# A change to a kernel

A Trainium2 kernel in raw Bass. Each change is traced through the code before it is run; then its result is given, and at the end why.

## The inputs

From the reference program:

~~~python
kernel_name = 'mk_adaln_attn_ffn_d1_seqx_r8_a2a8ef'
~~~

The reference program's inputs, by name, type and shape:

~~~text
x: float32 [64, 32, 512]
itok_B_0_15: int32 [64]
itok_B_2_6: int32 [64]
L0_cond_weights: float32 [16, 32, 32]
L0_attn_qkv_w: float32 [12288, 512]
L0_attn_out_w: float32 [512, 4096]
L0_attn_gate_w: float32 [4096, 512]
L0_attn_norm_w: float32 [4096]
L0_cond2_W_gate: float32 [1376, 512]
L0_cond2_W_up: float32 [1376, 512]
L0_cond2_W_down: float32 [512, 1376]
L0_cond2_A_gate: float32 [1, 16, 16, 512]
L0_cond2_B_gate: float32 [1, 16, 1376, 16]
L0_cond2_A_up: float32 [1, 16, 16, 512]
L0_cond2_B_up: float32 [1, 16, 1376, 16]
L0_cond2_A_down: float32 [1, 16, 16, 1376]
L0_cond2_B_down: float32 [1, 16, 512, 16]
L0_ffn_weight_real: float32 [512, 512]
L0_ffn_bias: float32 [512]
~~~

## The kernel

This version passes the check below. Parts that the changes do not touch are left out, as marked.

~~~python
from contextlib import ExitStack
import numpy as np
import concourse.bass as bass
from concourse import mybir
F32 = mybir.dt.float32
F32R = mybir.dt.float32r
I32 = mybir.dt.int32
U32 = mybir.dt.uint32
ALU = mybir.AluOpType
ACT = mybir.ActivationFunctionType
P = 128
BATCH, SEQ, HID = 64, 32, 512
TOK = BATCH * SEQ
KH = HID // P
NT = 512
NC = TOK // NT
TILES = TOK // P
TPC = NT // P
# ... lines 19 to 25 stand in the diff
HD = HEADS * D
# ... lines 27 to 39 stand in the diff
def ck(c):
# ... lines 41 to 48 stand in the diff
        def sb(name, shape, dt=F32, scope=ctx):
            return scope.enter_context(nc.sbuf_tensor(name, shape, dt))
        banks = [ctx.enter_context(nc.psum_tensor(f"bank{n}", [P, NT], F32)) for n in range(8)]
        bank_q, bank_k, bank_g, bank_v, bank_s, bank_o, bank_x0, bank_x1 = banks
# ... lines 53 to 68 stand in the diff
        aidx = sb("aidx", [P, NG], U32)
        ones = sb("ones", [P, P])
        ident = sb("ident", [P, P])
        bias_sb = sb("bias_sb", [P, KH])
        alpha = sb("alpha", [P, KH])
        att = ExitStack()
# ... lines 75 to 87 left out
        qt = sb("qt", [P, NT], F32, att)
        kt = sb("kt", [P, NT], F32, att)
        vt = sb("vt", [P, TILES, 2 * D], F32, att)
        tg = sb("tg", [P, NT], F32, att)
        sq = sb("sq", [P, NT], F32, att)
        t1 = sb("t1", [P, NT], F32, att)
        go_hi = sb("go_hi", [P, NT], F32R, att)
# ... lines 95 to 124 stand in the diff
        ld_w = [sem(f"ld_w{p}") for p in range(4)]
        ld_v = sem("ld_v")
        ld_m = [sem(f"ld_m{p}") for p in range(2)]
        idx_done, mixw_zero, mixw_done = sem("idx_done"), sem("mixw_zero"), sem("mixw_done")
        mix_done, mix_hi, mix_lo = sem("mix_done"), sem("mix_hi"), sem("mix_lo")
        acc_zero = sem("acc_zero")
        wh_done, wl_done, vh_done, vl_done = sem("wh_done"), sem("wl_done"), sem("vh_done"), sem("vl_done")
        q_done, k_done, g_done, v_done = sem("q_done"), sem("k_done"), sem("g_done"), sem("v_done")
        s_done, o_done, out_done = sem("s_done"), sem("o_done"), sem("out_done")
        q_sil, k_sil, v_sil, g_tanh, sq_done = sem("q_sil"), sem("k_sil"), sem("v_sil"), sem("g_tanh"), sem("sq_done")
        s_masked, t1_done, goh_done, go_done = sem("s_masked"), sem("t1_done"), sem("goh_done"), sem("go_done")
# ... lines 136 to 153 stand in the diff
        def bank_mix(n):
            return banks[n] if n < KH else [bank_o, bank_x0, bank_x1][(n - KH) % 3]
        x_tiles = acc[:, :, :].rearrange("p k (a n) -> p (k a) n", n=HID)
        def three(pe, dst, w_h, w_l, x_h, x_l, first, last):
            pe.matmul(dst, w_h, x_h, start=first, stop=False)
            pe.matmul(dst, w_h, x_l, start=False, stop=False)
            return pe.matmul(dst, w_l, x_h, start=False, stop=last)
        block = ctx.enter_context(nc.Block())
        @block.sync
        def _(sp):
            sp.dma_start(cidx[:, :], cond_idx).then_inc(ld_small, 16)
            sp.dma_start(const[:, :], consts).then_inc(ld_small, 16)
            def load_x(c):
                at = slice(c * TPC, (c + 1) * TPC)
                sp.dma_start(x_tiles[:, at, :], x_tok[:, at, :]).then_inc(ld_x[c], 16)
            load_x(0)
            sp.dma_start(raw_v[:, :, :], v_w[0]).then_inc(ld_v, 16)
            for p in range(4):
                sp.dma_start(raw[:, p, :], head_w[0, p]).then_inc(ld_w[p], 16)
# ... lines 173 to 179 stand in the diff
            def load_head(n):
                for p in range(4):
                    sp.wait_ge(wl_done, 4 * n + p - 3)
                    sp.dma_start(raw[:, p, :], head_w[bass.ds(n, 1), p].rearrange("a p n -> p (a n)")
                                 ).then_inc(ld_w[p], 16)
            load_head(1)
            with sp.Fori(1, HEADS // 2) as m:
                sp.wait_ge(vl_done, 2 * m)
                sp.dma_start(raw_v[:, :, :], v_w[bass.ds(m, 1)].rearrange("a p k n -> p (a k) n")
                             ).then_inc(ld_v, 16)
                load_head(2 * m)
                load_head(2 * m + 1)
            sp.wait_ge(out_acc, 4 * LAST)
# ... lines 193 to 209 stand in the diff
                sp.dma_start(out[o, :, ck(c)], res[:, n % 4, :]).then_inc(stored[n % 4], 16)
            for r in range(4):
                sp.wait_ge(stored[r], 16 * NC * KH // 4)
        @block.gpsimd
        def _(pool):
            pool.wait_ge(idx_done, 1)
            for t in range(TILES):
                pool.indirect_dma_start(gath[:, t, :], None, cond_w,
                                        bass.IndirectOffsetOnAxis(ap=gidx[:, t:t + 1], axis=0)
                                        ).then_inc(ld_gath[t // TPC], 16)
            pool.memset(ones[:, :], 1.0).then_inc(ones_set, 1)
            pool.memset(sq_acc[:, :], 0.0).then_inc(acc_zero, 1)
# ... lines 222 to 226 left out
            pool.wait_ge(mix_done, NC * KH)
            for c in range(NC):
                pool.memset(acc[:, :, ck(c)], 0.0).then_inc(acc_zero, 1)
            with pool.Fori(1, HEADS // 2) as m:
# ... lines 231 to 233 left out
            def gather_a(g):
                if g >= 2:
                    pool.wait_ge(at_done, g - 1)
# ... lines 237 to 247 stand in the diff
                                   ALU.subtract).then_inc(x1_lo, 1)
            pool.wait_ge(ridx_done, 3)
            pool.wait_ge(out_acc, 4 * LAST)
            pool.memset(fstep[:, :], 2 * CONDS * RANK).then_inc(fidx_done, 1)
            gather_a(0)
# ... lines 253 to 260 stand in the diff
                    gather_a(2 * c + 3)
            pool.wait_ge(x1_lo, NC)
# ... lines 263 to 282 stand in the diff
                pe.wait_ge(ld_x[c], 16)
                pe.wait_ge(mixw_done, 4 * (c + 1))
                for k in range(KH):
# ... lines 286 to 288 left out
                    for t in range(TPC):
                        mm = pe.matmul(bank_mix(n)[:, col(t)], x_tiles[:, c * TPC + t, col(k)],
                                       mixw[:, c * TPC + t, :], start=True, stop=True)
                    mm.then_inc(mix_done, 1)
            def project(par, part, c, dst, done):
                for k in range(KH):
                    mm = three(pe, dst[:, :], w_hi[par][:, part, col(k)], w_lo[par][:, part, col(k)],
                               hx_hi[:, k, ck(c)], hx_lo[:, k, ck(c)], k == 0, k == KH - 1)
                mm.then_inc(done, 1)
            def project_v(c, half):
                for t in range(2 * half, 2 * half + 2):
                    at = col(c * TPC + t)
                    for k in range(KH):
                        mm = three(pe, bank_v[:, col(t % 2, 2 * D)], hx_hi[:, k, at], hx_lo[:, k, at],
                                   v_hi[:, k, :], v_lo[:, k, :], k == 0, k == KH - 1)
                mm.then_inc(v_done, 1)
            def attend(u, v, par, c):
                pe.wait_ge(s_masked, u + 1)
                pe.wait_ge(v_sil, 2 * v)
                wait(pe, t1_done, u)
                wait(pe, sq_done, u)
                for t in range(TPC):
                    mm = pe.matmul(bank_o[:, col(t)], vt[:, c * TPC + t, col(par)], sm[:, col(t)],
# ... lines 312 to 321 left out
            def unit(i, j):
                u, c, par, h, m = 8 * i + j, j % 4, j // 4 % 2, 2 * i + j // 4, i + j // 8
                bc, bpar, bh, bm = (j - 1) % 4, (j - 1) // 4 % 2, 2 * i + (j - 1) // 4, i + (j - 1) // 8
# ... lines 325 to 354 left out
                for t in range(TPC):
                    mm = pe.matmul(bank_s[:, col(t)], kt[:, col(t)], qt[:, col(t)], start=True, stop=True)
# ... lines 357 to 365 left out
            pe.wait_ge(mix_lo, NC * KH)
# ... lines 367 to 370 left out
            def sum_squares(c):
                pe.wait_ge(sq_added, LAST + c + 1)
                wait(pe, ms_done, c)
# ... lines 374 to 380 left out
            attend(UNITS - 1, 4 * (HEADS // 2), 1, NC - 1)
            def transpose_a(g):
                pe.wait_ge(ld_ag[g % 2], 16 * (g // 2) + 16)
                wait(pe, at_copied, 2 * g)
                for m in range(2):
                    for k in range(KH):
                        mm = pe.transpose(banks[m][:, col(k)], ag[:, g % 2, col(KH * m + k)], ident[:, :])
# ... lines 388 to 394 stand in the diff
            for g in range(NG):
                if g == 2:
                    for n in range(4):
                        project_out(UNITS - 1, 1, n)
                    sum_squares(NC - 1)
                if g + 1 < NG:
                    transpose_a(g + 1)
                pe.wait_ge(at_copied, 2 * g + 2)
                pe.wait_ge(x1_done, g // GPC + 1)
                if g >= 2:
                    pe.wait_ge(rank_masked, g - 1)
                for m in range(2):
                    for k in range(KH):
# ... lines 408 to 487 stand in the diff
                    n = KH * c + o
                    if n >= 4:
                        pe.wait_ge(res_act, n - 3)
                    for k in range(KH):
                        pe.matmul(banks[4 + n % 4][:, :], sgn[:, k, col(o)], y_hi[:, c % 2, k, :],
                                  start=(k == 0), stop=False)
                        mm = pe.matmul(banks[4 + n % 4][:, :], sgn[:, k, col(o)], y_lo[:, c % 2, k, :],
# ... lines 495 to 501 stand in the diff
        @block.scalar
        def _(act):
            def head_hi(n, p, par):
                act.wait_ge(ld_w[p], 16 * n + 16)
                act.activation(w_hi[par][:, p, :], raw[:, p, :], ACT.Copy).then_inc(wh_done, 1)
            def v_hi_half(m, half):
                if half == 0:
                    act.wait_ge(ld_v, 16 * m + 16)
                at = slice(2 * half, 2 * half + 2)
                act.activation(v_hi[:, at, :], raw_v[:, at, :], ACT.Copy).then_inc(vh_done, 1)
# ... lines 512 to 516 left out
            def silu_v(u_v, c, half):
                act.wait_ge(v_done, 2 * u_v + half + 1)
                act.activation(vt[:, c * TPC + 2 * half:c * TPC + 2 * half + 2, :],
                               bank_v[:, :].rearrange("p (t n) -> p t n", t=2), ACT.Silu).then_inc(v_sil, 1)
            def square(u):
                act.wait_ge(o_done, u + 1)
                wait(act, sq_added, u)
# ... lines 524 to 560 left out
            def x1_his(c):
                act.wait_ge(x1_done, c + 1)
                act.activation(hx_hi[:, :, ck(c)], acc[:, :, ck(c)], ACT.Copy).then_inc(x1_hi, 1)
# ... lines 564 to 588 left out
            copy_at(7)
            def ffn_hi(f, p, par):
# ... lines 591 to 624 stand in the diff
                    act.wait_ge(y_done, n + 1)
                    if c >= 2 and o == 0:
                        act.wait_ge(lin_done, KH * (c - 1))
                    act.activation(y_hi[:, c % 2, o, :], acc[:, o, ck(c)], ACT.Copy).then_inc(yh_done, 1)
            y_his(0)
            for c in range(NC):
# ... lines 631 to 637 stand in the diff
                    if n >= 4:
                        act.wait_ge(stored[n % 4], 16 * (n // 4))
                    act.activation(res[:, n % 4, :], banks[4 + n % 4][:, :], ACT.Identity,
                                   scale=alpha[:, o:o + 1], bias=bias_sb[:, o:o + 1]).then_inc(res_act, 1)
        @block.vector
        def _(dve):
            dve.wait_ge(ld_small, 32)
            dve.tensor_scalar(gidx[:, :], cidx[:, :], float(SEQ), const[:, 0:1], ALU.mult, ALU.add
                              ).then_inc(idx_done, 1)
            dve.memset(mixw[:, :, :], 0.0).then_inc(mixw_zero, 1)
            def head_lo(n, p, par):
                dve.wait_ge(wh_done, 4 * n + p + 1)
                dve.tensor_tensor(w_lo[par][:, p, :], raw[:, p, :], w_hi[par][:, p, :].bitcast(F32),
                                  ALU.subtract).then_inc(wl_done, 1)
            def v_lo_half(m, half):
                dve.wait_ge(vh_done, 2 * m + half + 1)
                at = slice(2 * half, 2 * half + 2)
                dve.tensor_tensor(v_lo[:, at, :], raw_v[:, at, :], v_hi[:, at, :].bitcast(F32),
                                  ALU.subtract).then_inc(vl_done, 1)
            def mixing_weights(c):
                ts = slice(c * TPC, (c + 1) * TPC)
                dve.wait_ge(ld_gath[c], 16 * TPC)
                for b in range(4):
                    rows = slice(SEQ * b, SEQ * (b + 1))
                    dve.tensor_copy(mixw[rows, ts, rows], gath[rows, ts, :]).then_inc(mixw_done, 1)
# ... lines 663 to 696 left out
            def add_out(u, c, n):
                dve.wait_ge(out_done, 4 * u + n + 1)
                dve.tensor_tensor(acc[:, n, ck(c)], acc[:, n, ck(c)], bank_out[n % 2][:, :], ALU.add
                                  ).then_inc(out_acc, 1)
            def unit(i, j, ahead=True, extra=None):
                u, c, par, h, m = 8 * i + j, j % 4, j // 4 % 2, 2 * i + j // 4, i + j // 8
                bc, bpar = (j - 1) % 4, (j - 1) // 4 % 2
# ... lines 704 to 717 left out
                if j > 0:
                    add_out(u - 1, bc, 2)
                    add_out(u - 1, bc, 3)
            unit(0, 0)
            for c in range(1, NC):
                mix_los(c)
# ... lines 724 to 741 stand in the diff
            def mean(c):
                at = sq_acc[:, ck(c)]
                dve.wait_ge(ss_done, c + 1)
                dve.tensor_scalar(at, bank_v[:, :], 4.0 / HD, EPS, ALU.mult, ALU.add).then_inc(ms_done, 1)
                dve.wait_ge(ms_done, c + 1)
                dve.reciprocal(at, at).then_inc(rec_done, 1)
            def norm(c):
                at = acc[:, :, ck(c)]
                dve.wait_ge(rstd_done, c + 1)
                dve.tensor_tensor(at, at, sq_acc[:, ck(c)].unsqueeze(1).to_broadcast([P, KH, NT]),
                                  ALU.mult).then_inc(nrm_done, 1)
                dve.wait_ge(nrm_done, c + 1)
                dve.wait_ge(ld_xt[c], 16)
# ... lines 755 to 763 stand in the diff
                     extra={6: lambda: norm(0), 7: lambda: norm(1)}.get(j))
                if j in (5, 6):
                    mean(j - 5)
            gate_o(UNITS - 1, 1, NC - 1)
            mask_ranks(0)
            mask_ranks(1)
            for n in range(4):
                add_out(UNITS - 1, NC - 1, n)
            mean(2)
            norm(2)
            mask_ranks(2)
# ... lines 775 to 825 stand in the diff
                    dve.wait_ge(bd_done, n + 1)
                    dve.tensor_tensor(acc[:, o, ck(c)], acc[:, o, ck(c)], bank_bd[n % 2][:, :], ALU.add
# ... lines 828 to 842 stand in the diff
                    dve.wait_ge(yh_done, n + 1)
# ... lines 844 to 849 stand in the diff
                    y_los(c + 1)
                for o in range(KH):
                    n = KH * c + o
                    r = res[:, n % 4, :]
                    dve.wait_ge(res_act, n + 1)
                    dve.tensor_tensor(r, r, hx_hi[:, o, ck(c)].bitcast(F32), ALU.add).then_inc(res_a, 1)
                    dve.wait_ge(res_a, n + 1)
                    dve.tensor_tensor(r, r, hx_lo[:, o, ck(c)].bitcast(F32), ALU.add).then_inc(res_done, 1)
# ... lines 858 to 868 left out
def kernel(**inputs):
# ... lines 870 to 873 left out
    lora = np.asarray(inputs["itok_B_2_6"]).astype(np.int32)
    def chunked(w):
        return np.asarray(w).reshape(-1, KH, P).transpose(2, 1, 0)
# ... lines 877 to 880 left out
    head_w = np.stack([by_head[:, 0].reshape(HEADS, P, HID), by_head[:, 1].reshape(HEADS, P, HID),
                       gate.reshape(HEADS, P, HID), outw], 1)
    v_w = by_head[:, 2].reshape(HEADS // 2, 2, P, KH, D).transpose(0, 2, 3, 1, 4).reshape(
        HEADS // 2, P, KH, 2 * D)
    norm = np.asarray(inputs["L0_attn_norm_w"]).reshape(HEADS, D, 1)
    misc = np.concatenate([decay_masks(), norm], 2)
    def padded(w, axis):
        shape = list(w.shape)
        shape[axis] = FC * P - F
# ... lines 890 to 920 stand in the diff
    nc = bacc.Bacc("TRN2", target_bir_lowering=False, num_devices=1)
    args = {n: nc.dram_tensor(n + "_dram", a.shape, mybir.dt.from_np(a.dtype), kind="ExternalInput").ap()
            for n, a in arrays.items()}
    out = nc.dram_tensor("out_dram", (KH, P, TOK), F32, kind="ExternalOutput").ap()
    build(nc, *args.values(), out)
    r = run_bass_kernel_spmd(nc, [{n + "_dram": a for n, a in arrays.items()}], core_ids=[0])
    got = np.asarray(r.results[0]["out_dram"])
    return got.reshape(HID, TOK).T.reshape(BATCH, SEQ, HID)
~~~

## The check

Each version is built for the chip and then run in the instruction-level simulator with its race detector on. The run must end, and the outputs must be finite and agree with the reference within bounds. A version can fail by a data race, a semaphore race, a deadlock, NaN or inf, wrong values, a read of memory that it has not written, or a refusal by the build. The simulator fills memory that was never written with NaN and refuses most reads of bytes that still belong to an earlier tile.

## Change 1, to the kernel above

~~~diff
--- before.py
+++ after.py
@@ -19,7 +19,6 @@
 BPC = NT // SEQ
 HEADS, D = 32, 128
 CONDS, RANK = 16, 16
-RK = CONDS * RANK // P
 F = 1376
 FC = -(-F // P)
 EPS = 1e-5
@@ -27,13 +26,13 @@
 UNITS = HEADS * NC
 FUNITS = FC * NC
 Q, K, G, O = range(4)
-FOUT = KH + RK
 GB = P // RANK
 GT = GB * SEQ
 NG = TOK // GT
 GPC = NT // GT
 LAST = UNITS - NC
-FW_AT = [0, 512, 1024, 1536, 1792]
+FW_AT = [0, HID, 2 * HID, 3 * HID]
+FP = len(FW_AT) - 1
 def wait(eng, sem, value):
     if not isinstance(value, int) or value > 0:
         eng.wait_ge(sem, value)
@@ -41,8 +40,8 @@
     return slice(c * NT, (c + 1) * NT)
 def col(n, w=P):
     return slice(n * w, (n + 1) * w)
-def build(nc, x_tok, x_t, cond_idx, lora_idx, rank_idx, consts, eye, cond_w, head_w, v_w, misc, a_w,
-          ffn_w, b_w, bdown_w, lin_t, bias, out):
+def build(nc, x_tok, x_t, cond_idx, rank_idx, consts, eye, cond_w, head_w, v_w, misc, a_w,
+          ffn_w, b_w, bdown_w, lin_n, lin_t, bias, out):
     with ExitStack() as ctx:
         def sem(name):
             return ctx.enter_context(nc.semaphore(name))
@@ -53,16 +52,13 @@
         bank_out = [bank_x0, bank_x1]
         bank_rank = [bank_s, bank_g]
         bank_f = [bank_s, bank_o, bank_x0, bank_x1]
-        bank_bd = [bank_g, bank_v]
+        bank_bd = [bank_v, bank_q]
         acc = sb("acc", [P, KH, TOK])
         hx_hi = sb("hx_hi", [P, KH, TOK], F32R)
         hx_lo = sb("hx_lo", [P, KH, TOK], F32R)
         sq_acc = sb("sq_acc", [P, TOK])
-        const = sb("const", [P, 4 + GB])
+        const = sb("const", [P, 2 + GB])
         cidx = sb("cidx", [P, TILES], I32)
-        lidx = sb("lidx", [P, BATCH], I32)
-        lidxf = sb("lidxf", [P, BATCH])
-        lmask = sb("lmask", [P, RK, BATCH])
         ridx = sb("ridx", [P, NG], I32)
         fidx = sb("fidx", [P, 2, NG], U32)
         fstep = sb("fstep", [P, NG], U32)
@@ -95,30 +91,43 @@
         go_lo = sb("go_lo", [P, NT], F32R, att)
         gidx = sb("gidx", [P, TILES], U32, att)
         att.close()
-        lt = sb("lt", [P, 4, TOK])
+        norm_stage = ExitStack()
+        lt = sb("lt", [P, NC, TOK], F32, norm_stage)
         x_c = [lt[:, c, :].rearrange("p (k n) -> p k n", k=KH) for c in range(NC)]
-        fb = [lt[:, 2 + par, :].rearrange("p (g n) -> p g n", g=NG) for par in range(2)]
-        td = sb("td", [P, RK, TOK])
-        ag = td[:, 0, :].rearrange("p (b n) -> p b n", b=2)
-        agt = td[:, 1, :].rearrange("p (b n) -> p b n", b=2)
-        bdw = sb("bdw", [P, RK, HID])
-        lin_tt = sb("lin_tt", [P, KH, HID])
+        rk = lt[:, 0:2, :]
+        ag = sb("ag", [P, 2, 2 * HID], F32, norm_stage)
+        agt = sb("agt", [P, 2, 2 * HID], F32, norm_stage)
+        norm_stage.close()
+        rk_lo = sb("rk_lo", [P, 2, TOK], F32R)
+        rk_hi = sb("rk_hi", [P, 2, TOK], F32R)
+        td = sb("td", [P, TOK])
+        bdg = [sb(f"bdg{n}", [P, GPC, HID]) for n in range(2)]
         ffn = ExitStack()
-        fraw = sb("fraw", [P, FW_AT[-1]], F32, ffn)
-        fa_hi = sb("fa_hi", [P, NT], F32R, ffn)
-        fa_lo = sb("fa_lo", [P, NT], F32R, ffn)
-        fw_hi, fw_lo = [], []
-        for par in range(2):
-            fw_hi.append(sb(f"fw_hi{par}", [P, FW_AT[-1]], F32R, ffn))
-            fw_lo.append(sb(f"fw_lo{par}", [P, FW_AT[-1]], F32R, ffn))
+        fw_hi, fw_lo = [None, None], [None, None]
+        for par in (1, 0):
+            fw_hi[par] = sb(f"fw_hi{par}", [P, FW_AT[-1]], F32R, ffn)
+            fw_lo[par] = sb(f"fw_lo{par}", [P, FW_AT[-1]], F32R, ffn)
+            if par == 1:
+                fraw = sb("fraw", [P, FW_AT[-1]], F32, ffn)
+                fa_hi = sb("fa_hi", [P, NT], F32R, ffn)
+                fa_lo = sb("fa_lo", [P, NT], F32R, ffn)
+        lraw = sb("lraw", [P, 2, GPC, 3 * P], F32, ffn)
+        lb_hi = sb("lb_hi", [P, 2, GPC, 2 * P], F32R, ffn)
+        lb_lo = sb("lb_lo", [P, 2, GPC, 2 * P], F32R, ffn)
+        la_hi = sb("la_hi", [P, 2, GPC * P], F32R, ffn)
+        la_lo = sb("la_lo", [P, 2, GPC * P], F32R, ffn)
         sg = sq_acc[:, 0:NT]
         ft = sq_acc[:, NT:2 * NT]
         ffn.close()
-        y_hi = sb("y_hi", [P, 2, KH, NT], F32R)
-        y_lo = sb("y_lo", [P, 2, KH, NT], F32R)
+        lin_stage = ExitStack()
+        lin_tt = sb("lin_tt", [P, KH, HID], F32, lin_stage)
+        lin_stage.close()
         sgn = sb("sgn", [P, KH, HID], F32R)
-        res = lt[:, 0, :].rearrange("p (r n) -> p r n", r=4)
-        absw = [fraw[:, col(k, HID)] for k in range(KH - 1)] + [sq_acc[:, 2 * NT:2 * NT + HID]]
+        bdg.append(sb("bdg2", [P, GPC, HID]))
+        res = sb("res", [P, 4, NT])
+        y_lo = rk_lo[:, :, :].rearrange("p a (o n) -> p a o n", o=KH)
+        y_hi = rk_hi[:, :, :].rearrange("p a (o n) -> p a o n", o=KH)
+        lin_rows = [fraw[:, col(k, HID)] for k in range(KH - 1)] + [sq_acc[:, 2 * NT:2 * NT + HID]]
         ld_small, ones_set, ld_late = sem("ld_small"), sem("ones_set"), sem("ld_late")
         ld_gath = [sem(f"ld_gath{c}") for c in range(NC)]
         ld_x = [sem(f"ld_x{c}") for c in range(NC)]
@@ -136,18 +145,20 @@
         sq_added, out_acc = sem("sq_added"), sem("out_acc")
         ld_xt = [sem(f"ld_xt{c}") for c in range(NC)]
         ld_ag = [sem(f"ld_ag{n}") for n in range(2)]
-        lidxf_done, lmask_done, ridx_done = sem("lidxf_done"), sem("lmask_done"), sem("ridx_done")
+        ridx_done, rk_hi_done, rk_lo_done = sem("ridx_done"), sem("rk_hi_done"), sem("rk_lo_done")
         fidx_done, fidx_seen, at_done, at_copied = sem("fidx_done"), sem("fidx_seen"), sem("at_done"), sem("at_copied")
         ss_done, ms_done, rec_done, rstd_done = sem("ss_done"), sem("ms_done"), sem("rec_done"), sem("rstd_done")
         nrm_done, x1_done, x1_hi, x1_lo = sem("nrm_done"), sem("x1_done"), sem("x1_hi"), sem("x1_lo")
         rank_done, rank_masked, facc_zero = sem("rank_done"), sem("rank_masked"), sem("facc_zero")
-        ld_f = [sem(f"ld_f{p}") for p in range(4)]
-        ld_fb = [sem(f"ld_fb{p}") for p in range(2)]
+        ld_f = [sem(f"ld_f{p}") for p in range(FP)]
+        ld_lw = [sem(f"ld_lw{p}") for p in range(2)]
+        lbh_done, lbl_done, lah_done, lal_done = sem("lbh_done"), sem("lbl_done"), sem("lah_done"), sem("lal_done")
+        la_done, td_done, td_acc = sem("la_done"), sem("td_done"), sem("td_acc")
         fh_done, fl_done = sem("fh_done"), sem("fl_done")
         fg_done, fu_done, fo_done = sem("fg_done"), sem("fu_done"), sem("fo_done")
         fg_sil, fact_done, fah_done, fal_done, f_acc = sem("fg_sil"), sem("fact_done"), sem("fah_done"), sem("fal_done"), sem("f_acc")
-        ld_bd, ld_lt = sem("ld_bd"), sem("ld_lt")
-        sgn_done, abs_done, asum_done, alpha_done = sem("sgn_done"), sem("abs_done"), sem("asum_done"), sem("alpha_done")
+        ld_bd = [sem(f"ld_bd{n}") for n in range(3)]
+        ld_ln, ld_lt, sgn_done, alpha_done = sem("ld_ln"), sem("ld_lt"), sem("sgn_done"), sem("alpha_done")
         td_masked, bd_done, y_done, yh_done, yl_done = sem("td_masked"), sem("bd_done"), sem("y_done"), sem("yh_done"), sem("yl_done")
         lin_done, res_act, res_a, res_done = sem("lin_done"), sem("res_act"), sem("res_a"), sem("res_done")
         stored = [sem(f"stored{r}") for r in range(4)]
@@ -173,7 +184,6 @@
             load_x(1)
             load_x(2)
             load_x(3)
-            sp.dma_start(lidx[:, :], lora_idx).then_inc(ld_late, 16)
             sp.dma_start(ridx[:, :], rank_idx).then_inc(ld_late, 16)
             sp.dma_start(bias_sb[:, :], bias).then_inc(ld_late, 16)
             sp.dma_start(ident[:, :], eye).then_inc(ld_late, 16)
@@ -193,17 +203,20 @@
             for c in range(NC):
                 sp.dma_start(lt[:, c, :], x_t[:, c, :]).then_inc(ld_xt[c], 16)
             sp.wait_ge(out_acc, 4 * UNITS)
-            for p in range(4):
+            for p in range(FP):
                 sp.dma_start(fraw[:, FW_AT[p]:FW_AT[p + 1]], ffn_w[0, :, FW_AT[p]:FW_AT[p + 1]]
                              ).then_inc(ld_f[p], 16)
-            sp.dma_start(bdw[:, :, :], bdown_w).then_inc(ld_bd, 16)
-            sp.dma_start(lin_tt[:, :, :], lin_t).then_inc(ld_lt, 16)
             with sp.Fori(1, FC) as f:
-                for p in range(4):
-                    sp.wait_ge(fl_done, 4 * f + p - 3)
+                for p in range(FP):
+                    sp.wait_ge(fl_done, FP * f + p - FP + 1)
                     sp.dma_start(fraw[:, FW_AT[p]:FW_AT[p + 1]],
                                  ffn_w[bass.ds(f, 1), :, FW_AT[p]:FW_AT[p + 1]].rearrange("a p n -> p (a n)")
                                  ).then_inc(ld_f[p], 16)
+            sp.wait_ge(fl_done, FP * FC)
+            for o in range(KH):
+                sp.dma_start(lin_rows[o], lin_n[o]).then_inc(ld_ln, 16)
+            sp.wait_ge(fo_done, KH * (FUNITS - NC))
+            sp.dma_start(lin_tt[:, :, :], lin_t).then_inc(ld_lt, 16)
             for n in range(NC * KH):
                 c, o = n // KH, n % KH
                 sp.wait_ge(res_done, n + 1)
@@ -237,11 +250,18 @@
                 pool.indirect_dma_start(ag[:, g % 2, :], None, a_w,
                                         bass.IndirectOffsetOnAxis(ap=aidx[:, g:g + 1], axis=0)
                                         ).then_inc(ld_ag[g % 2], 16)
-            def gather_fb(par):
-                for g in range(NG):
-                    pool.indirect_dma_start(fb[par][:, g, :], None, b_w,
-                                            bass.IndirectOffsetOnAxis(ap=fidx[:, par, g:g + 1], axis=0)
-                                            ).then_inc(ld_fb[par], 16)
+            def gather_lora(slot, par, c):
+                for g in range(GPC):
+                    n = GPC * c + g
+                    pool.indirect_dma_start(lraw[:, slot, g, :], None, b_w,
+                                            bass.IndirectOffsetOnAxis(ap=fidx[:, par, n:n + 1], axis=0)
+                                            ).then_inc(ld_lw[slot], 16)
+            def gather_bdown(c):
+                for g in range(GPC):
+                    n = GPC * c + g
+                    pool.indirect_dma_start(bdg[c % 3][:, g, :], None, bdown_w,
+                                            bass.IndirectOffsetOnAxis(ap=aidx[:, n:n + 1], axis=0)
+                                            ).then_inc(ld_bd[c % 3], 16)
             def split_x1(c):
                 pool.wait_ge(x1_hi, c + 1)
                 pool.tensor_tensor(hx_lo[:, :, ck(c)], acc[:, :, ck(c)], hx_hi[:, :, ck(c)].bitcast(F32),
@@ -253,8 +273,9 @@
             gather_a(1)
             for c in range(NC):
                 if c == NC - 1:
-                    pool.wait_ge(x1_done, NC - 1)
-                    gather_fb(0)
+                    pool.wait_ge(out_acc, 4 * UNITS)
+                    gather_lora(0, 0, 0)
+                    gather_lora(1, 0, 1)
                 split_x1(c)
                 if c < NC - 1:
                     gather_a(2 * c + 2)
@@ -263,20 +284,31 @@
             for c in range(NC):
                 pool.wait_ge(rank_done, GPC * (c + 1))
                 pool.memset(acc[:, :, ck(c)], 0.0).then_inc(facc_zero, 1)
-            pool.memset(td[:, :, :], 0.0).then_inc(facc_zero, 1)
-            gather_fb(1)
-            def next_fb(m, par):
-                pool.wait_ge(fu_done, 8 * m - 4 + 4 * par)
-                pool.tensor_tensor(fidx[:, par, :], fidx[:, par, :], fstep[:, :], ALU.add
-                                   ).then_inc(fidx_done, 1)
-                pool.wait_ge(fidx_done, 2 * m + par)
+            pool.memset(td[:, :], 0.0).then_inc(facc_zero, 1)
+            gather_bdown(0)
+            gather_bdown(1)
+            def next_lora(m, j):
+                u, c, par, f = 8 * m + j, j % 4, j // 4 % 2, 2 * m + j // 4
+                pool.wait_ge(lbl_done, u - 1)
+                pool.wait_ge(la_done, u - 1)
+                if c == 0 and not (isinstance(f, int) and f < 2):
+                    pool.tensor_tensor(fidx[:, par, :], fidx[:, par, :], fstep[:, :], ALU.add
+                                       ).then_inc(fidx_done, 1)
+                    pool.wait_ge(fidx_done, f)
                 pool.sem_inc(fidx_seen, 1)
-                gather_fb(par)
+                gather_lora(j % 2, par, c)
             pool.wait_ge(fidx_done, 1)
-            with pool.Fori(1, FC // 2) as m:
-                next_fb(m, 0)
-                next_fb(m, 1)
-            next_fb(FC // 2, 0)
+            for j in range(2, 8):
+                next_lora(0, j)
+            with pool.Fori(1, FUNITS // 8) as m:
+                for j in range(8):
+                    next_lora(m, j)
+            for j in range(FUNITS % 8):
+                next_lora(FUNITS // 8, j)
+            pool.wait_ge(fo_done, KH * (FUNITS - NC))
+            gather_bdown(2)
+            pool.wait_ge(bd_done, KH)
+            gather_bdown(3)
         @block.tensor
         def _(pe):
             def mix(c):
@@ -388,7 +420,7 @@
                 mm.then_inc(at_done, 1)
             pe.wait_ge(q_sil, UNITS)
             pe.wait_ge(k_sil, UNITS)
-            pe.wait_ge(ld_late, 64)
+            pe.wait_ge(ld_late, 48)
             transpose_a(0)
             pe.wait_ge(s_masked, UNITS)
             pe.wait_ge(g_tanh, UNITS)
@@ -408,80 +440,95 @@
                         mm = pe.matmul(bank_rank[g % 2][:, col(m, GT)], agt[:, g % 2, col(KH * m + k)],
                                        acc[:, k, col(g, GT)], start=(k == 0), stop=(k == KH - 1))
                 mm.then_inc(rank_done, 1)
-            def up_or_gate(par, part, c, dst, done):
+            def transpose_la(u, slot, chunk_loads):
+                pe.wait_ge(ld_lw[slot], 16 * GPC * chunk_loads)
+                wait(pe, lal_done, u)
+                for g in range(GPC):
+                    mm = pe.transpose(bank_v[:, col(g)], lraw[:, slot, g, col(2)], ident[:, :])
+                mm.then_inc(la_done, 1)
+            def up_or_gate(u, j, part, c, dst, done):
+                par, slot = j // 4 % 2, j % 2
                 for k in range(KH):
                     at = slice(FW_AT[part] + k * P, FW_AT[part] + (k + 1) * P)
                     three(pe, dst[:, :], fw_hi[par][:, at], fw_lo[par][:, at],
                           hx_hi[:, k, ck(c)], hx_lo[:, k, ck(c)], k == 0, False)
+                if part == 0:
+                    pe.wait_ge(lbl_done, u + 1)
                 for g in range(GPC):
-                    mm = pe.matmul(dst[:, col(g, GT)], fb[par][:, GPC * c + g, col(part)],
-                                   lt[:, part, col(GPC * c + g, GT)], start=False, stop=(g == GPC - 1))
+                    at = col(GPC * c + g, GT)
+                    mm = three(pe, dst[:, col(g, GT)], lb_hi[:, slot, g, col(part)],
+                               lb_lo[:, slot, g, col(part)], rk_hi[:, part, at], rk_lo[:, part, at],
+                               False, g == GPC - 1)
                 mm.then_inc(done, 1)
+            def down_ranks(u, j):
+                pe.wait_ge(fal_done, u + 1)
+                pe.wait_ge(lal_done, u + 1)
+                wait(pe, td_acc, u)
+                for g in range(GPC):
+                    mm = three(pe, bank_g[:, col(g, GT)], la_hi[:, j % 2, col(g)], la_lo[:, j % 2, col(g)],
+                               fa_hi[:, col(g, GT)], fa_lo[:, col(g, GT)], True, True)
+                mm.then_inc(td_done, 1)
             def funit(i, j, front=True):
                 u, c, par, f = 8 * i + j, j % 4, j // 4 % 2, 2 * i + j // 4
                 bpar, bf = (j - 1) // 4 % 2, 2 * i + (j - 1) // 4
-                def downs(ns):
-                    for n in ns:
-                        g = FOUT * (u - 1) + n
-                        if n == 0:
-                            pe.wait_ge(fal_done, u)
-                            if (j - 1) % 4 == 0:
-                                pe.wait_ge(fl_done, 4 * bf + 4)
+                def downs():
+                    for n in range(KH):
+                        g = KH * (u - 1) + n
+                        if n == 0 and (j - 1) % 4 == 0:
+                            pe.wait_ge(fl_done, FP * bf + FP)
                         if not isinstance(g, int) or g > 3:
                             pe.wait_ge(f_acc, g - 3)
                         at = slice(FW_AT[2] + n * P, FW_AT[2] + (n + 1) * P)
-                        three(pe, bank_f[(FOUT * (j - 1) + n) % 4][:, :], fw_hi[bpar][:, at],
-                              fw_lo[bpar][:, at], fa_hi[:, :], fa_lo[:, :], True, True
-                              ).then_inc(fo_done, 1)
+                        three(pe, bank_f[n][:, :], fw_hi[bpar][:, at], fw_lo[bpar][:, at],
+                              fa_hi[:, :], fa_lo[:, :], True, True).then_inc(fo_done, 1)
                 if front:
                     if isinstance(i, int) and i == 0:
                         pe.wait_ge(x1_lo, c + 1)
+                    if isinstance(i, int) and i == 0 and j < NC:
+                        pe.wait_ge(rk_lo_done, c + 1)
                     if c == 0:
-                        pe.wait_ge(fl_done, 4 * f + 1)
-                        pe.wait_ge(ld_fb[par], 16 * NG * (i + j // 8) + 16 * NG)
+                        pe.wait_ge(fl_done, FP * f + 1)
                     wait(pe, fg_sil, u)
-                    up_or_gate(par, 0, c, bank_q, fg_done)
+                    up_or_gate(u, j, 0, c, bank_q, fg_done)
                 if j > 0:
-                    downs(range(3))
+                    down_ranks(u - 1, j - 1)
+                    downs()
                 if front:
+                    if not (isinstance(i, int) and u == FUNITS - 1):
+                        transpose_la(u + 1, (j + 1) % 2, 4 * i + (j + 1) // 2 + 1)
                     if c == 0:
-                        pe.wait_ge(fl_done, 4 * f + 2)
+                        pe.wait_ge(fl_done, FP * f + 2)
                     wait(pe, fact_done, u)
-                    up_or_gate(par, 1, c, bank_k, fu_done)
-                if j > 0:
-                    downs(range(3, FOUT))
+                    up_or_gate(u, j, 1, c, bank_k, fu_done)
+            pe.wait_ge(ms_done, NC)
+            transpose_la(0, 0, 1)
+            funit(0, 0)
             pe.wait_ge(rank_masked, NG)
-            funit(0, 0)
             funit(0, 1)
             pe.wait_ge(x1_lo, NC)
+            pe.wait_ge(rk_lo_done, NC)
             with pe.Fori(0, FC // 2 - 1) as i:
                 for j in range(2, 10):
                     funit(i, j)
             def bdown(c):
                 pe.wait_ge(td_masked, c + 1)
+                pe.wait_ge(ld_bd[c % 3], 16 * GPC * (c // 3 + 1))
                 for o in range(KH):
                     n = KH * c + o
                     if n >= 2:
                         pe.wait_ge(y_done, n - 1)
-                    for r in range(RK):
-                        mm = pe.matmul(bank_bd[n % 2][:, :], bdw[:, r, col(o)], td[:, r, ck(c)],
-                                       start=(r == 0), stop=(r == RK - 1))
+                    for g in range(GPC):
+                        mm = pe.matmul(bank_bd[n % 2][:, col(g, GT)], bdg[c % 3][:, g, col(o)],
+                                       td[:, col(GPC * c + g, GT)], start=True, stop=True)
                     mm.then_inc(bd_done, 1)
-            def sum_weights():
-                pe.wait_ge(abs_done, KH)
-                for o in range(KH):
-                    for k in range(KH):
-                        mm = pe.matmul(bank_bd[0][:, o:o + 1], absw[k][:, col(o)], ones[:, 0:1],
-                                       start=(k == 0), stop=(k == KH - 1))
-                mm.then_inc(asum_done, 1)
-            for j in range(2, 13):
-                funit(FC // 2 - 1, j, front=j < 12)
-                if j == 9:
-                    sum_weights()
-                    pe.wait_ge(alpha_done, 1)
-                    pe.wait_ge(ld_bd, 16)
-                if j >= 10:
-                    bdown(j - 10)
+            for j in range(2, 12):
+                funit(FC // 2 - 1, j)
+            pe.wait_ge(lal_done, FUNITS)
+            pe.wait_ge(fg_sil, FUNITS)
+            bdown(0)
+            funit(FC // 2 - 1, 12, front=False)
+            bdown(1)
+            bdown(2)
             def linear(c):
                 pe.wait_ge(yl_done, KH * (c + 1))
                 for o in range(KH):
@@ -495,7 +542,7 @@
                                        start=False, stop=(k == KH - 1))
                     mm.then_inc(lin_done, 1)
             bdown(NC - 1)
-            pe.wait_ge(f_acc, FOUT * FUNITS)
+            pe.wait_ge(f_acc, KH * FUNITS)
             pe.wait_ge(sgn_done, KH)
             for c in range(NC):
                 linear(c)
@@ -591,34 +638,51 @@
                 act.wait_ge(ld_f[p], 16 * f + 16)
                 at = slice(FW_AT[p], FW_AT[p + 1])
                 act.activation(fw_hi[par][:, at], fraw[:, at], ACT.Copy).then_inc(fh_done, 1)
+            def ranks_hi(c):
+                act.wait_ge(rank_masked, GPC * (c + 1))
+                act.activation(rk_hi[:, :, ck(c)], rk[:, :, ck(c)], ACT.Copy).then_inc(rk_hi_done, 1)
+            def lora_hi(u, slot, slot_loads):
+                act.wait_ge(ld_lw[slot], 16 * GPC * slot_loads)
+                act.activation(lb_hi[:, slot, :, :], lraw[:, slot, :, 0:2 * P], ACT.Copy).then_inc(lbh_done, 1)
+                act.wait_ge(la_done, u + 1)
+                act.activation(la_hi[:, slot, :], bank_v[:, 0:GPC * P], ACT.Copy).then_inc(lah_done, 1)
             def funit(i, j, ahead=True):
                 u, c, par, f = 8 * i + j, j % 4, j // 4 % 2, 2 * i + j // 4
                 act.wait_ge(fg_done, u + 1)
                 wait(act, fact_done, u)
                 act.activation(sg, bank_q[:, :], ACT.Silu).then_inc(fg_sil, 1)
-                if ahead:
+                if ahead and c < FP:
                     ffn_hi(f + 1, c, 1 - par)
+                if isinstance(u, int) and u + 1 < NC - 1:
+                    ranks_hi(c + 1)
+                if not (isinstance(i, int) and u == FUNITS - 1):
+                    lora_hi(u + 1, (j + 1) % 2, 4 * i + (j + 1) // 2 + 1)
                 act.wait_ge(fact_done, u + 1)
                 act.activation(fa_hi[:, :], ft, ACT.Copy).then_inc(fah_done, 1)
-            for p in range(4):
-                ffn_hi(0, p, 0)
+            act.wait_ge(x1_done, NC)
+            ranks_hi(0)
+            ffn_hi(0, 0, 0)
+            lora_hi(0, 0, 1)
+            ffn_hi(0, 1, 0)
+            ffn_hi(0, 2, 0)
             funit(0, 0)
             funit(0, 1)
+            ranks_hi(3)
             with act.Fori(0, FC // 2 - 1) as i:
                 for j in range(2, 10):
                     funit(i, j)
             for j in range(2, 12):
                 funit(FC // 2 - 1, j, ahead=j < 8)
-                if j == 8:
-                    act.wait_ge(fl_done, 4 * FC)
+                if j == 9:
+                    act.wait_ge(ld_ln, 16 * KH)
+                    for o in range(KH):
+                        act.activation(lin_rows[o], lin_rows[o], ACT.Abs, scale=1.0 / HID,
+                                       accum_out=alpha[:, o:o + 1]).then_inc(alpha_done, 1)
+                if j == 11:
                     act.wait_ge(ld_lt, 16)
                     for k in range(KH):
-                        act.activation(absw[k], lin_tt[:, k, :], ACT.Abs).then_inc(abs_done, 1)
-                if j == 9:
-                    act.wait_ge(fo_done, FOUT * (FUNITS - NC))
-                    for k in range(KH):
                         act.activation(sgn[:, k, :], lin_tt[:, k, :], ACT.Sign).then_inc(sgn_done, 1)
-            act.wait_ge(fo_done, FOUT * FUNITS)
+            act.wait_ge(fo_done, KH * FUNITS)
             def y_his(c):
                 for o in range(KH):
                     n = KH * c + o
@@ -631,7 +695,7 @@
                 if c + 1 < NC:
                     y_his(c + 1)
                 if c == 0:
-                    act.wait_ge(alpha_done, 1)
+                    act.wait_ge(alpha_done, KH)
                 for o in range(KH):
                     n = KH * c + o
                     act.wait_ge(lin_done, n + 1)
@@ -724,18 +788,13 @@
             dve.wait_ge(acc_zero, 2)
             unit(0, 1)
             dve.wait_ge(acc_zero, 1 + NC)
-            dve.wait_ge(ld_late, 64)
-            dve.tensor_scalar(aidx[:, :], ridx[:, :], float(RANK), const[:, 3:4], ALU.mult, ALU.add
+            dve.wait_ge(ld_late, 48)
+            dve.tensor_scalar(aidx[:, :], ridx[:, :], float(RANK), const[:, 1:2], ALU.mult, ALU.add
                               ).then_inc(ridx_done, 1)
             dve.wait_ge(ridx_done, 1)
             for par in range(2):
                 dve.tensor_scalar(fidx[:, par, :], aidx[:, :], float(par * CONDS * RANK), None, ALU.add
                                   ).then_inc(ridx_done, 1)
-            dve.tensor_copy(lidxf[:, :], lidx[:, :]).then_inc(lidxf_done, 1)
-            dve.wait_ge(lidxf_done, 1)
-            for r in range(RK):
-                dve.tensor_scalar(lmask[:, r, :], lidxf[:, :], const[:, 1 + r:2 + r], 0.5,
-                                  ALU.is_equal, ALU.mult).then_inc(lmask_done, 1)
             with dve.Fori(0, HEADS // 2 - 1) as i:
                 for j in range(2, 10):
                     unit(i, j)
@@ -755,9 +814,9 @@
                 dve.tensor_tensor(at, at, x_c[c], ALU.add).then_inc(x1_done, 1)
             def mask_ranks(g):
                 dve.wait_ge(rank_done, g + 1)
-                dve.tensor_tensor(lt[:, 0:2, col(g, GT)].rearrange("p m (b s) -> p m b s", s=SEQ),
+                dve.tensor_tensor(rk[:, :, col(g, GT)].rearrange("p m (b s) -> p m b s", s=SEQ),
                                   bank_rank[g % 2][:, :].rearrange("p (m b s) -> p m b s", m=2, s=SEQ),
-                                  const[:, 4:4 + GB].unsqueeze(1).unsqueeze(3).to_broadcast([P, 2, GB, SEQ]),
+                                  const[:, 2:2 + GB].unsqueeze(1).unsqueeze(3).to_broadcast([P, 2, GB, SEQ]),
                                   ALU.mult).then_inc(rank_masked, 1)
             for j in range(2, 8):
                 unit(HEADS // 2 - 1, j, ahead=j < 4,
@@ -775,51 +834,69 @@
             mean(3)
             mask_ranks(3)
             norm(3)
-            for g in range(4, NG):
-                mask_ranks(g)
+            mask_ranks(4)
+            mask_ranks(5)
+            def ranks_lo(c):
+                dve.wait_ge(rk_hi_done, c + 1)
+                dve.tensor_tensor(rk_lo[:, :, ck(c)], rk[:, :, ck(c)], rk_hi[:, :, ck(c)].bitcast(F32),
+                                  ALU.subtract).then_inc(rk_lo_done, 1)
+            def lora_lo(u, slot):
+                dve.wait_ge(lbh_done, u + 1)
+                dve.tensor_tensor(lb_lo[:, slot, :, :], lraw[:, slot, :, 0:2 * P],
+                                  lb_hi[:, slot, :, :].bitcast(F32), ALU.subtract).then_inc(lbl_done, 1)
+                dve.wait_ge(lah_done, u + 1)
+                dve.tensor_tensor(la_lo[:, slot, :], bank_v[:, 0:GPC * P],
+                                  la_hi[:, slot, :].bitcast(F32), ALU.subtract).then_inc(lal_done, 1)
             def ffn_lo(f, p, par):
-                dve.wait_ge(fh_done, 4 * f + p + 1)
+                dve.wait_ge(fh_done, FP * f + p + 1)
                 at = slice(FW_AT[p], FW_AT[p + 1])
                 dve.tensor_tensor(fw_lo[par][:, at], fraw[:, at], fw_hi[par][:, at].bitcast(F32),
                                   ALU.subtract).then_inc(fl_done, 1)
-            def add_down(u, j, n):
-                c = j % 4
-                dve.wait_ge(fo_done, FOUT * u + n + 1)
-                dst = acc[:, n, ck(c)] if n < KH else td[:, n - KH, ck(c)]
-                dve.tensor_tensor(dst, dst, bank_f[(FOUT * j + n) % 4][:, :], ALU.add).then_inc(f_acc, 1)
+            def add_down(u, c, n):
+                dve.wait_ge(fo_done, KH * u + n + 1)
+                dve.tensor_tensor(acc[:, n, ck(c)], acc[:, n, ck(c)], bank_f[n][:, :], ALU.add
+                                  ).then_inc(f_acc, 1)
             def funit(i, j, front=True, ahead=True):
                 u, c, par, f = 8 * i + j, j % 4, j // 4 % 2, 2 * i + j // 4
+                bc = (j - 1) % 4
                 if j > 0:
-                    for n in range(3):
-                        add_down(u - 1, j - 1, n)
-                if ahead:
+                    dve.wait_ge(td_done, u)
+                    dve.tensor_tensor(td[:, ck(bc)], td[:, ck(bc)], bank_g[:, :], ALU.add
+                                      ).then_inc(td_acc, 1)
+                    for n in range(KH):
+                        add_down(u - 1, bc, n)
+                if ahead and c < FP:
                     ffn_lo(f + 1, c, 1 - par)
-                if j > 0:
-                    for n in range(3, FOUT):
-                        add_down(u - 1, j - 1, n)
+                if isinstance(u, int) and u + 1 < NC - 1:
+                    ranks_lo(c + 1)
                 if front:
+                    if not (isinstance(i, int) and u == FUNITS - 1):
+                        lora_lo(u + 1, (j + 1) % 2)
                     dve.wait_ge(fu_done, u + 1)
                     dve.wait_ge(fg_sil, u + 1)
                     dve.tensor_tensor(ft, sg, bank_k[:, :], ALU.mult).then_inc(fact_done, 1)
                     dve.wait_ge(fah_done, u + 1)
                     dve.tensor_tensor(fa_lo[:, :], ft, fa_hi[:, :].bitcast(F32), ALU.subtract
                                       ).then_inc(fal_done, 1)
-            for p in range(4):
-                ffn_lo(0, p, 0)
+            ranks_lo(0)
+            ffn_lo(0, 0, 0)
+            lora_lo(0, 0)
+            mask_ranks(6)
+            mask_ranks(7)
+            ffn_lo(0, 1, 0)
+            ffn_lo(0, 2, 0)
             funit(0, 0)
             dve.wait_ge(facc_zero, 1 + NC)
             funit(0, 1)
+            ranks_lo(3)
             with dve.Fori(0, FC // 2 - 1) as i:
                 for j in range(2, 10):
                     funit(i, j)
-            dve.wait_ge(lmask_done, RK)
             def mask_td(c):
-                dve.wait_ge(f_acc, FOUT * (FUNITS - NC + c + 1))
-                for r in range(RK):
-                    at = td[:, r, ck(c)].rearrange("p (b s) -> p b s", s=SEQ)
-                    half = lmask[:, r, c * BPC:(c + 1) * BPC].unsqueeze(2).to_broadcast([P, BPC, SEQ])
-                    m = dve.tensor_tensor(at, at, half, ALU.mult)
-                m.then_inc(td_masked, 1)
+                dve.wait_ge(td_acc, FUNITS - NC + c + 1)
+                at = td[:, ck(c)].rearrange("p (g b s) -> p g b s", g=GPC, s=SEQ)
+                half = const[:, 2:2 + GB].unsqueeze(1).unsqueeze(3).to_broadcast([P, GPC, GB, SEQ])
+                dve.tensor_tensor(at, at, half, ALU.mult).then_inc(td_masked, 1)
             def add_bdown(c):
                 for o in range(KH):
                     n = KH * c + o
@@ -828,15 +905,11 @@
                                       ).then_inc(y_done, 1)
             for j in range(2, 13):
                 funit(FC // 2 - 1, j, front=j < 12, ahead=j < 8)
-                if j == 9:
-                    dve.wait_ge(asum_done, 1)
-                    dve.tensor_scalar(alpha[:, :], bank_bd[0][:, 0:KH], 1.0 / HID, None, ALU.mult
-                                      ).then_inc(alpha_done, 1)
-                if 10 <= j < 12:
-                    add_bdown(j - 10)
                 if j >= 9:
                     mask_td(j - 9)
-            add_bdown(2)
+                if j == 11:
+                    add_bdown(0)
+            add_bdown(1)
             def y_los(c):
                 for o in range(KH):
                     n = KH * c + o
@@ -844,6 +917,7 @@
                     dve.tensor_tensor(y_lo[:, c % 2, o, :], acc[:, o, ck(c)],
                                       y_hi[:, c % 2, o, :].bitcast(F32), ALU.subtract).then_inc(yl_done, 1)
             y_los(0)
+            add_bdown(2)
             add_bdown(3)
             for c in range(NC):
                 if c + 1 < NC:
@@ -890,31 +964,31 @@
         return np.concatenate([w, np.zeros(shape, w.dtype)], axis)
     def hidden(w):
         return padded(np.asarray(w), 0).reshape(FC, P, KH, P).transpose(0, 3, 2, 1).reshape(FC, P, HID)
-    downw = padded(np.asarray(inputs["L0_cond2_W_down"]), 1).reshape(HID, FC, P).transpose(1, 2, 0)
-    adown = padded(np.asarray(inputs["L0_cond2_A_down"])[0], 2).reshape(CONDS * RANK, FC, P).transpose(1, 2, 0)
+    down_w = padded(np.asarray(inputs["L0_cond2_W_down"]), 1).reshape(HID, FC, P).transpose(1, 2, 0)
     ffn_w = np.concatenate([hidden(inputs["L0_cond2_W_gate"]), hidden(inputs["L0_cond2_W_up"]),
-                            downw, adown], 2)
+                            down_w], 2)
     def ranks(w):
         w = padded(np.asarray(w)[0], 1).transpose(0, 2, 1).reshape(CONDS * RANK, FC, P)
         return w.transpose(1, 0, 2).reshape(FC * CONDS * RANK, P)
-    b_w = np.concatenate([ranks(inputs["L0_cond2_B_gate"]), ranks(inputs["L0_cond2_B_up"])], 1)
+    adown = padded(np.asarray(inputs["L0_cond2_A_down"])[0], 2).reshape(CONDS * RANK, FC, P)
+    b_w = np.concatenate([ranks(inputs["L0_cond2_B_gate"]), ranks(inputs["L0_cond2_B_up"]),
+                          adown.transpose(1, 0, 2).reshape(FC * CONDS * RANK, P)], 1)
     a_w = np.concatenate([np.asarray(inputs[n])[0].reshape(CONDS * RANK, HID)
                           for n in ("L0_cond2_A_gate", "L0_cond2_A_up")], 1)
-    bdown = np.asarray(inputs["L0_cond2_B_down"])[0].transpose(0, 2, 1).reshape(RK, P, HID).transpose(1, 0, 2)
+    bdown = np.asarray(inputs["L0_cond2_B_down"])[0].transpose(0, 2, 1).reshape(CONDS * RANK, HID)
     lin = np.asarray(inputs["L0_ffn_weight_real"])
     rows = np.arange(P)
-    consts = np.stack([rows % SEQ, rows // RANK, rows // RANK + P // RANK, rows % RANK]
+    consts = np.stack([rows % SEQ, rows % RANK]
                       + [0.5 * (rows // RANK == j) for j in range(GB)], 1).astype(np.float32)
     arrays = dict(
         x_tok=x.reshape(TILES, P, HID).transpose(1, 0, 2),
         x_t=x.reshape(NC, NT, KH, P).transpose(3, 0, 2, 1).reshape(P, NC, KH * NT),
         cond_idx=np.repeat(cond.reshape(TILES, 4).T, SEQ, 0),
-        lora_idx=np.repeat(lora.reshape(1, BATCH), P, 0),
         rank_idx=np.repeat(lora.reshape(NG, GB).T, RANK, 0),
         consts=consts, eye=np.eye(P, dtype=np.float32),
         cond_w=np.asarray(inputs["L0_cond_weights"]).reshape(CONDS * SEQ, SEQ),
         head_w=head_w, v_w=v_w, misc=misc, a_w=a_w, ffn_w=ffn_w, b_w=b_w, bdown_w=bdown,
-        lin_t=chunked(lin),
+        lin_n=lin.reshape(KH, P, HID), lin_t=chunked(lin),
         bias=np.asarray(inputs["L0_ffn_bias"]).reshape(KH, P).T,
     )
     arrays = {n: np.ascontiguousarray(a) for n, a in arrays.items()}
~~~

### Trace

1. The diff, in order.
- Constants: RK and FOUT go. FW_AT = [0,512,1024,1536] and FP = 3.
- Signature: lora_idx goes, lin_n comes. Argument order must follow `arrays`.
- Banks: bank_bd becomes [bank_v, bank_q].
- Buffers: lt, ag and agt sit in norm_stage. rk_lo, rk_hi, td and bdg0/1 reuse their bytes. The ffn stage gains lraw, lb_* and la_*. sgn, bdg2 and res follow, with y_* inside rk_*.
- Semaphores: ld_lw, lbh/lbl/lah/lal, la_done, td_done, td_acc, rk_hi/lo_done, ld_bd[3] and ld_ln.
- SP: three fraw parts, then lin_n, then lin_t.
- Pool: per-unit gather_lora and per-chunk gather_bdown.
- PE: transpose_la to bank_v, down_ranks to bank_g, a new bdown.
- ACT and DVE: rank, LoRA and alpha work.
- Host: arrays regrouped.

2. Space. The stage base is 49152 B (lt 32768, ag 8192, agt 8192). rk_lo 16384 + rk_hi 16384 + td 8192 + two bdg of 4096 also make 49152. The ffn stage is 4×6144 + 6144 + 2×2048 + 6144 + 2×4096 + 2×2048 = 53248, so 102400. The old peak was lt 32768 + td 16384 + bdw 4096 + lin_tt 8192 + the y/sgn tail 40960 = 102400, or 101376 with its ffn stage. Persistent tiles shrink by lidx, lidxf, lmask and 8 bytes of const. The peak does not rise.

3. Does the rank aliasing destroy live data? rk is lt[:,0:2], the same bytes as rk_lo, and `ranks_lo` subtracts element on element in place. While rk_lo chunk 0 is written, groups 6 and 7 are unmasked, but they lie in chunk 3's columns. rk_hi covers lt[:,2:4], that is x_c[2] and x_c[3]. ACT's `act.wait_ge(x1_done, NC)` stands before ranks_hi(0), after norm(3) has read them. mask_ranks(0) follows norm(1). Closed.

4. td lies on ag, bdg0/1 on agt. Pool passes rank_done ≥ 8 before the td memset and gather_bdown(0). All rank matmuls, and the transposes before them on PE, are then complete.

5. lraw is gathered after `pool.wait_ge(out_acc, 4 * UNITS)`, the threshold SP uses for fraw. The full att layout and some Pool lines are left out; printed attention reads on PE precede the final add_out. Index tile fidx is covered by ridx_done ≥ 3.

6. LoRA slots. Unit u uses slot u%2 and load u//2+1. `transpose_la(u + 1, (j + 1) % 2, 4 * i + (j + 1) // 2 + 1)` for u=0 gives slot 1, threshold 32; for u=17 (i=1, j=9) it prepares unit 18, slot 0, load 10; for u=42 (i=4, j=10) unit 43, slot 1, load 22. next_lora for u waits lbl_done and la_done ≥ u-1, covering unit u-2. ACT and PE have passed their slot waits by then, so no later DMA increment can satisfy them.

7. Can fidx be rewritten under a gather? f=2 at u=8 waits lbl_done ≥ 7, so unit 6's loads have landed; par 0 was last used at unit 3. fstep's memset gives fidx_done 1, f=2 gives 2, and f=10 gives 10, matching `pool.wait_ge(fidx_done, f)`.

8. Are la/lb buffers overwritten while PE reads them? ACT writes lb_hi for u+1 after fg_done ≥ u+1. PE issues unit u-1's up before unit u's gate, and the Trainium skill states that matmuls complete in program order. la_hi for u+1 needs la_done ≥ u+2, and that transpose follows down_ranks(u-1). bank_v: transpose u+1 waits lal_done ≥ u+1, after both readers. The first waits ms_done ≥ 4, which frees it from mean.

9. Start-up progress. DVE masks groups 0-5, so PE can pass rank_masked ≥ 6 for g=7 and reach transpose_la(0). ACT's ranks_hi(0) needs 2 masks. lora_hi(0) needs la_done 1; lora_lo(0) follows, then masks 6 and 7. PE funit(0,0) touches q, k and v only, so its running before rank_masked ≥ 8 leaves bank_s and bank_g alone. funit(0,1) comes after that wait. rk_lo counts 1, 2, then 4 match the DVE calls at units 0, 1 and after.

10. A steady unit. PE runs gate, down_ranks(u-1), downs(u-1), transpose u+1, up. DVE first adds td and four downs, which meets f_acc, then lora_lo(u+1), then fact. ACT silus, splits weights, does lora_hi(u+1), then waits fact_done. No cycle appears. fa_hi for u needs fu_done ≥ u+1, after the reads for u-1. Parts: fraw part p for f waits 3f+p-2, exactly (f-1,p). Part 2 of the other parity is overwritten at c=2, after PE's last down of that parity at c=0.

11. Accumulation bits. down_ranks and bdown use start=True in column halves of one bank. The Trainium skill on PSUM says such a matmul clears bits over the whole 2 KiB bank, not data. Each half finishes before the next starts, so nothing resumes on cleared bits. Gate and up open once at k=0, and LoRA terms add.

12. Tail. lin_tt occupies fw_hi1 and 2 KiB of fw_lo1; bdg2 lies in the rest of fw_lo1. Both wait fo_done ≥ 160, and the last f=10 uses parity 0. sgn equals lin_tt's bytes, written in place per k on ACT. res covers fraw and fa_hi; linear waits f_acc ≥ 176, and ACT waits alpha_done ≥ 4. lin_n loads wait fl_done ≥ 33.

13. bdown(0) waits lal_done and fg_sil ≥ 44, freeing v and q. mask_td(0) at j=9 has td_acc 41. DVE add_bdown(0) at j=11 releases n=2 and 3. PE funit 12 then gives fo_done 176, ACT y_his(0) runs, and DVE does add_bdown(1), y_los(0), add_bdown(2). bdown(2) n=10 needs y_done 9, which arrives. gather_bdown(3) refills slot 0 after bd_done ≥ 4; its wait value is 64. y_* overwrite rk_* only after all units.

14. Values. aidx uses const[:,1] = rows%RANK, matching the host. Masks in const[:,2:10] carry 0.5 for both ranks and td. b_w has 384 columns; the third block transposes to [F, rank]. bdown rows are cond*16+rank, as aidx addresses. lin_n rows with Abs at scale 1/512 and accum_out give the row mean that the ones-matmul gave. Argument order agrees, and ld_late has three loads, 48. Operands are legal: Pool touches SBUF only, and PSUM is read by ACT and DVE.

15. Forecast: no fault found. The riskiest access is la_hi's slot rewrite, closed by `act.wait_ge(la_done, u + 1)`; the residual doubt is the unprinted att layout.

Verdict before the run: it passes the check (chance of passing: 85 in 100).

### Result

The version passed the check.

## Why change 1 passed

A near version failed with a data race:

~~~text
RaceCondition: Single-core race (core 0)
WRITE(fa_hi) without proper synchronization with prior op READ(fa_hi) which is PE instruction #10532, but this WRITE is only synchronized with PE instructions through #10529.
Prior Instruction I-2691 :  PE Matmult out=[dt.float32@bank7_set:[[512, 128], [1, 512]]] in=[dt.float32r@fa_hi_set:[[512, 128], [1, 512]], dt.float32r@fw_lo0_set+1408:[[1536, 128], [1, 128]]] start_tensor_calc=False stop_tensor_calc=True tile_size=(128, 128) tile_position=(0, 0)  update:S[fo_done]++1
[cut]
~~~

From that version to this one:

~~~diff
--- before.py
+++ after.py
@@ -472,6 +472,6 @@
                 u, c, par, f = 8 * i + j, j % 4, j // 4 % 2, 2 * i + j // 4
                 bpar, bf = (j - 1) // 4 % 2, 2 * i + (j - 1) // 4
-                def downs(ns):
-                    for n in ns:
+                def downs():
+                    for n in range(KH):
                         g = KH * (u - 1) + n
                         if n == 0 and (j - 1) % 4 == 0:
@@ -493,5 +493,5 @@
                 if j > 0:
                     down_ranks(u - 1, j - 1)
-                    downs(range(3))
+                    downs()
                 if front:
                     if not (isinstance(i, int) and u == FUNITS - 1):
@@ -501,6 +501,4 @@
                     wait(pe, fact_done, u)
                     up_or_gate(u, j, 1, c, bank_k, fu_done)
-                if j > 0:
-                    downs(range(3, KH))
             pe.wait_ge(ms_done, NC)
             transpose_la(0, 0, 1)
@@ -866,5 +864,5 @@
                     dve.tensor_tensor(td[:, ck(bc)], td[:, ck(bc)], bank_g[:, :], ALU.add
                                       ).then_inc(td_acc, 1)
-                    for n in range(3):
+                    for n in range(KH):
                         add_down(u - 1, bc, n)
                 if ahead and c < FP:
@@ -878,7 +876,4 @@
                     dve.wait_ge(fg_sil, u + 1)
                     dve.tensor_tensor(ft, sg, bank_k[:, :], ALU.mult).then_inc(fact_done, 1)
-                if j > 0:
-                    add_down(u - 1, bc, 3)
-                if front:
                     dve.wait_ge(fah_done, u + 1)
                     dve.tensor_tensor(fa_lo[:, :], ft, fa_hi[:, :].bitcast(F32), ALU.subtract
~~~

The tightest place is ACT's rewrite of `fa_hi` for unit u, which PE reads in the downs of unit u-1. Directly before it ACT waits `act.wait_ge(fact_done, u + 1)`. DVE raises that count after `dve.wait_ge(fu_done, u + 1)`. PE raises `fu_done` on the last matmul of `up_or_gate(u, j, 1, c, bank_k, fu_done)`. Here `downs()` issues all four outputs before that call, and the Trainium skill says matmuls complete in program order, so `fu_done` covers every read.

The near version issued `downs(range(3, KH))` after the up, and DVE added output 3 only after incrementing `fact_done`. The message fits: `fw_lo0_set+1408` is 1024 + 3·128, so n = 3, and bank7 is `bank_f[3]`. The read is #10532 and the synchronization reaches #10529, likely the up's last matmul, followed by the three matmuls of n = 3.

The kernel before this change also issued downs after the up. There DVE ran `for n in range(3, FOUT)`, waiting on `fo_done`, before the product that raised `fact_done`, so ACT's wait covered those reads. The deciding rule comes from the code's waits, the message and that skill statement.

On a chip. No chip run of this version is shown, and a pass in the simulator leaves that open.

The trace in hindsight. The forecast was right. Step 10 decided it: "fa_hi for u needs fu_done ≥ u+1, after the reads for u-1", resting on its order of downs before up. It did not spell out the chain through `fact_done`, and step 15 called the `la_hi` rewrite riskiest, though the near version broke on `fa_hi`. Recounts agree: 102400 B in step 2, load 22 for unit 43, `fidx_done` 10, `fo_done` 160 and 176, `td_acc` 41 and the wait of 64. Step 5 rested on left-out lines for the att layout; the pass shows no fault there under the checker.

To carry over. When matmuls are moved across the one whose semaphore licenses a buffer's rewrite, check that every read of that buffer is issued before it, or that the rewriting chain waits for the later reads too, for example on their own semaphore or on that of a still later matmul.
